# A change to a kernel

A Trainium2 kernel in raw Bass. Each change is traced through the code before it is run; then its result is given, and at the end why.

## The inputs

From the reference program:

~~~python
kernel_name = 'mk_dlrm_tower_d1_rec_r8_7775a5'
~~~

The reference program's inputs, by name, type and shape:

~~~text
r_dense_features: float32 [512, 128]
ids: int32 [512, 26]
tbl_0: float32 [125000, 128]
tbl_1: float32 [12500, 128]
tbl_2: float32 [12500, 128]
tbl_3: float32 [12500, 128]
tbl_4: float32 [1250, 128]
tbl_5: float32 [1250, 128]
tbl_6: float32 [1250, 128]
tbl_7: float32 [1250, 128]
tbl_8: float32 [1000, 128]
tbl_9: float32 [12500, 128]
tbl_10: float32 [1000, 128]
tbl_11: float32 [1000, 128]
tbl_12: float32 [1000, 128]
tbl_13: float32 [1250, 128]
tbl_14: float32 [12500, 128]
tbl_15: float32 [1250, 128]
tbl_16: float32 [1000, 128]
tbl_17: float32 [1250, 128]
tbl_18: float32 [1250, 128]
tbl_19: float32 [12500, 128]
tbl_20: float32 [12500, 128]
tbl_21: float32 [12500, 128]
tbl_22: float32 [1000, 128]
tbl_23: float32 [1000, 128]
tbl_24: float32 [1000, 128]
tbl_25: float32 [1000, 128]
W_top1: float32 [607, 512]
b_top1: float32 [512]
W_top2: float32 [512, 256]
b_top2: float32 [256]
W_top3: float32 [256, 1]
~~~

## The kernel

This version passes the check below.

~~~python
import concourse.bass as bass
from concourse import mybir
from contextlib import ExitStack
BATCH = 512
DIM = 128
TABLES = 26
FEATS = TABLES + 1
ROWS = 128
TILES = BATCH // ROWS
HID1, HID2 = 512, 256
PAIRS = FEATS * (FEATS - 1) // 2
PICKED = [8, 10, 11, 12, 16, 22]
PICKS = len(PICKED)
PICK_VOCAB = 1000
PICK_CHUNKS = 8
PICK_PARTS = PICK_VOCAB // PICK_CHUNKS
PIECES = 2
GATHERED = [i for i in range(TABLES) if i not in PICKED]
FIXED = 1 + PICKS
SLOTS = [0] + [i + 1 for i in PICKED] + [i + 1 for i in GATHERED]
RING = 4
GROUP_SIZES = [4, 4, 3, 3, 2, 2, 1, 1]
GROUPS = [range(sum(GROUP_SIZES[:g]), sum(GROUP_SIZES[:g + 1])) for g in range(len(GROUP_SIZES))]
PAIR_ROWS = FEATS - 1
BUNCH = 16
BUNCHES = ROWS // BUNCH
USES = len(GROUPS) + BUNCHES
assert sum(GROUP_SIZES) == len(GATHERED) and USES % RING == 0 and len(GROUPS) % RING == 0
GROUPS_AFTER_PICK = [(), (0,), (1,), (2,), (3,), (4, 5, 6, 7)]
QUADS, QUAD = 4, 32
CHUNKS = -(-PAIR_ROWS // QUADS)
H1_TILES = HID1 // 128
H2_TILES = HID2 // 128
def dlrm_tower(nc, dense, ids, ids_picked, tables, w_dense, w_pairs, b1, w2, b2, w3, out):
    fp32 = mybir.dt.float32
    fp32r = mybir.dt.float32r
    i32 = mybir.dt.int32
    ALU = mybir.AluOpType
    ACT = mybir.ActivationFunctionType
    ctx = ExitStack()
    with ctx:
        def sb(name, shape, dt=fp32):
            return ctx.enter_context(nc.sbuf_tensor(name, shape, dt))
        def bank(name):
            return ctx.enter_context(nc.psum_tensor(name, [128, 512], fp32))
        def sem(name):
            return ctx.enter_context(nc.semaphore(name))
        idx = sb("idx", [ROWS, TILES, TABLES], i32)
        emb = sb("emb", [ROWS, len(GATHERED), DIM])
        dense_sb = sb("dense_sb", [ROWS, TILES, DIM])
        fixedT = sb("fixedT", [DIM, FIXED, BATCH])
        embT = sb("embT", [DIM, ROWS, FEATS])
        pick_ids = sb("pick_ids", [PICK_PARTS, PICKS, BATCH], i32)
        vocab = sb("vocab", [PICK_PARTS, PICK_CHUNKS])
        one_hot = [sb(f"one_hot{b}", [PICK_PARTS, PICK_CHUNKS, BATCH], fp32r) for b in range(2)]
        table = sb("table", [PICK_PARTS, PICKS, PICK_CHUNKS * DIM])
        high = [sb(f"high{b}", [PICK_PARTS, PICK_CHUNKS * DIM], fp32r) for b in range(2)]
        low = [sb(f"low{b}", [PICK_PARTS, PICK_CHUNKS * DIM], fp32r) for b in range(2)]
        z = sb("z", [128, CHUNKS, ROWS])
        h1 = sb("h1", [128, H1_TILES, ROWS])
        h2 = sb("h2", [128, H2_TILES, ROWS])
        y = sb("y", [1, BATCH])
        wd_in2 = sb("wd_in2", [DIM, 2, HID1])
        wd_sb = sb("wd_sb", [DIM, HID1])
        wp_sb = sb("wp_sb", [128, CHUNKS, HID1])
        w2_sb = sb("w2_sb", [128, H1_TILES, HID2])
        w3_sb = sb("w3_sb", [128, H2_TILES])
        b1_sb = sb("b1_sb", [128, H1_TILES])
        b2_sb = sb("b2_sb", [128, H2_TILES])
        ident = sb("ident", [128, 128])
        ring = [bank(f"ring{b}") for b in range(RING)]
        ps_h1 = [bank(f"ps_h1{b}") for b in range(2)]
        ps_h2 = [bank(f"ps_h2{m}") for m in range(H2_TILES)]
        ps_y = ps_h2[0][0:1, ROWS:2 * ROWS]
        ps_pick = ps_h2
        ps_dense = ps_h1[0]
        idx0_in = sem("idx0_in")
        idx_in = sem("idx_in")
        dense_in = sem("dense_in")
        pick_ids_in = [sem(f"pick_ids_in{i}") for i in range(PICKS)]
        table_in = [sem(f"table_in{i}") for i in range(PICKS)]
        gathered = [sem(f"gathered{g}") for g in range(len(GROUPS))]
        wd_in = sem("wd_in")
        wp_in = sem("wp_in")
        w2_in = sem("w2_in")
        small_in = sem("small_in")
        ident_clear = sem("ident_clear")
        ident_ready = sem("ident_ready")
        vocab_ready = sem("vocab_ready")
        z_clear = sem("z_clear")
        wd_ready = sem("wd_ready")
        high_ready = sem("high_ready")
        low_ready = sem("low_ready")
        one_hot_ready = sem("one_hot_ready")
        picked = sem("picked")
        dense_turned = sem("dense_turned")
        pick_out = sem("pick_out")
        dense_out = sem("dense_out")
        fixed_placed = sem("fixed_placed")
        filled = sem("filled")
        emptied = [sem(f"emptied{b}") for b in range(RING)]
        h1_sum = sem("h1_sum")
        h1_ready = [sem(f"h1_ready{b}") for b in range(2)]
        h2_sum = sem("h2_sum")
        h2_ready = [sem(f"h2_ready{k}") for k in range(H2_TILES)]
        y_sum = sem("y_sum")
        y_ready = sem("y_ready")
        out_done = sem("out_done")
        block = ctx.enter_context(nc.Block())
        def group_use(t, g):
            return t * USES + g
        def bunch_use(t, i):
            return t * USES + len(GROUPS) + i
        def copy_group(eng, copy, t, g):
            eng.wait_ge(filled, group_use(t, g) + 1)
            k = len(GROUPS[g])
            src = ring[g % RING][:, 0:k * ROWS].rearrange("p (f s) -> p s f", f=k)
            first = FIXED + GROUPS[g][0]
            copy(embT[:, :, first:first + k], src).then_inc(emptied[g % RING], 1)
        def copy_bunch(eng, copy, t, i):
            eng.wait_ge(filled, bunch_use(t, i) + 1)
            src = ring[i % RING][0:PAIR_ROWS, 0:BUNCH * PAIR_ROWS].rearrange("p (s g) -> p g s", g=PAIR_ROWS)
            for j in range(QUADS):
                cols = src[:, j::QUADS, :]
                last = copy(z[QUAD * j:QUAD * j + PAIR_ROWS, 0:cols.shape[1], i * BUNCH:(i + 1) * BUNCH], cols)
            last.then_inc(emptied[i % RING], 1)
        @block.sync
        def _(sp):
            ids_v = ids.rearrange("(t p) f -> p t f", p=ROWS)
            sp.dma_start(idx[:, 0, :], ids_v[:, 0, :]).then_inc(idx0_in, 16)
            for i in range(PICKS):
                if i >= 2:
                    sp.wait_ge(high_ready, i - 1)
                if i:
                    sp.dma_start(pick_ids[:, i, :], ids_picked[i:i + 1, :].to_broadcast([PICK_PARTS, BATCH])
                                 ).then_inc(pick_ids_in[i], 16)
                    sp.dma_start(table[:, i, :], tables[PICKED[i]].rearrange("(p c) d -> p (c d)", c=PICK_CHUNKS)
                                 ).then_inc(table_in[i], 16)
                else:
                    sp.dma_start(dense_sb[:, :, :], dense.rearrange("(t p) d -> p t d", p=ROWS)
                                 ).then_inc(dense_in, 16)
            sp.dma_start(idx[:, 1:TILES, :], ids_v[:, 1:TILES, :]).then_inc(idx_in, 16)
            sp.dma_start(wd_in2[:, :, :], w_dense).then_inc(wd_in, 16)
            sp.wait_ge(high_ready, PICKS - 1)
            for q in range(CHUNKS):
                sp.dma_start(wp_sb[:, q, :], w_pairs[:, q, :]).then_inc(wp_in, 16)
            sp.dma_start(w2_sb[:, :, :], w2.rearrange("(k p) n -> p k n", p=128)).then_inc(w2_in, 16)
            sp.dma_start(w3_sb[:, :], w3).then_inc(small_in, 16)
            sp.dma_start(b1_sb[:, :], b1).then_inc(small_in, 16)
            sp.dma_start(b2_sb[:, :], b2).then_inc(small_in, 16)
            sp.wait_ge(y_ready, TILES)
            sp.dma_start(out.rearrange("b o -> o b"), y[:, :]).then_inc(out_done, 16)
            sp.wait_ge(out_done, 16)
        @block.gpsimd
        def _(pool):
            nc.gpsimd.memset(ident[:, :], 0.0).then_inc(ident_clear, 1)
            nc.gpsimd.iota(vocab[:, :], [[1, PICK_CHUNKS]], base=0, channel_multiplier=PICK_CHUNKS,
                           allow_small_or_imprecise_dtypes=True).then_inc(vocab_ready, 1)
            pool.wait_ge(ident_clear, 1)
            nc.gpsimd.affine_select(out=ident[:, :], in_=ident[:, :], compare_op=ALU.not_equal, fill=1.0,
                                    base=0, pattern=[[-1, 128]], channel_multiplier=1).then_inc(ident_ready, 1)
            nc.gpsimd.memset(z[:, :, :], 0.0).then_inc(z_clear, 1)
            pool.wait_ge(idx0_in, 16)
            for t in range(TILES):
                if t == 1:
                    pool.wait_ge(idx_in, 16)
                for g, feats in enumerate(GROUPS):
                    if t:
                        pool.wait_ge(filled, group_use(t - 1, g) + 1)
                    for k in feats:
                        i = GATHERED[k]
                        pool.indirect_dma_start(emb[:, k, :], None, tables[i],
                                                bass.IndirectOffsetOnAxis(idx[:, t, i:i + 1], 0)
                                                ).then_inc(gathered[g], 16)
        @block.tensor
        def _(pe):
            def transpose_group(t, g):
                if not (isinstance(t, int) and t == 0):
                    pe.wait_ge(gathered[g], (t + 1) * (16 * len(GROUPS[g])))
                    pe.wait_ge(emptied[g % RING], t * (USES // RING) + g // RING)
                else:
                    pe.wait_ge(gathered[g], 16 * len(GROUPS[g]))
                    if g >= RING:
                        pe.wait_ge(emptied[g % RING], g // RING)
                for n, k in enumerate(GROUPS[g]):
                    last = nc.tensor.transpose(ring[g % RING][:, n * ROWS:(n + 1) * ROWS], emb[:, k, :], ident[:, :])
                last.then_inc(filled, 1)
            def pick_table(i):
                pe.wait_ge(high_ready, i + 1)
                if i >= 2:
                    pe.wait_ge(pick_out, i - 1)
                for n, part in enumerate((high[i % 2], low[i % 2])):
                    if n:
                        pe.wait_ge(low_ready, i + 1)
                    for c in range(PICK_CHUNKS):
                        if n == 0:
                            pe.wait_ge(one_hot_ready, i * PICK_CHUNKS + c + 1)
                        last = nc.tensor.matmul(ps_pick[i % 2][:, :], part[:, c * DIM:(c + 1) * DIM],
                                                one_hot[i % 2][:, c, :], start=(c == 0 and n == 0),
                                                stop=(c == PICK_CHUNKS - 1 and n == 1))
                last.then_inc(picked, 1)
            def pair_products(t):
                pe.wait_ge(fixed_placed, t + 1)
                for b in range(RING):
                    pe.wait_ge(emptied[b], bunch_use(t, b) // RING if isinstance(t, int)
                               else t * (USES // RING) + len(GROUPS) // RING)
                for i in range(BUNCHES):
                    if i >= RING:
                        pe.wait_ge(emptied[i % RING], t * (USES // RING) + (len(GROUPS) + i) // RING)
                    for n in range(BUNCH):
                        s = i * BUNCH + n
                        last = nc.tensor.matmul(ring[i % RING][0:PAIR_ROWS, n * PAIR_ROWS:(n + 1) * PAIR_ROWS],
                                                embT[:, s, 0:PAIR_ROWS], embT[:, s, 1:FEATS], start=True, stop=True)
                    last.then_inc(filled, 1)
            def h1_out(n):
                return ps_h1[n // 2][:, (n % 2) * ROWS:(n % 2 + 1) * ROWS]
            def layer1_dense(t):
                pe.wait_ge(fixed_placed, t + 1)
                for n in range(H1_TILES):
                    nc.tensor.matmul(h1_out(n), wd_sb[:, n * 128:(n + 1) * 128], embT[:, :, 0],
                                     start=(n % 2 == 0), stop=False, skip_group_check=True)
            def layer1_pairs(t):
                for b in range(RING):
                    pe.wait_ge(emptied[b], (t + 1) * (USES // RING))
                for n in range(H1_TILES):
                    for q in range(CHUNKS):
                        last = nc.tensor.matmul(h1_out(n), wp_sb[:, q, n * 128:(n + 1) * 128], z[:, q, :],
                                                start=False, stop=(q == CHUNKS - 1), skip_group_check=True)
                    if n % 2:
                        last.then_inc(h1_sum, 1)
            def layer2(t):
                for b in range(2):
                    pe.wait_ge(h1_ready[b], t + 1)
                    for m in range(H2_TILES):
                        for k in (2 * b, 2 * b + 1):
                            last = nc.tensor.matmul(ps_h2[m][:, 0:ROWS], w2_sb[:, k, m * 128:(m + 1) * 128],
                                                    h1[:, k, :], start=(k == 0), stop=(k == H1_TILES - 1))
                        if b:
                            last.then_inc(h2_sum, 1)
            def layer3(t):
                for k in range(H2_TILES):
                    pe.wait_ge(h2_ready[k], t + 1)
                    last = nc.tensor.matmul(ps_y, w3_sb[:, k:k + 1], h2[:, k, :],
                                            start=(k == 0), stop=(k == H2_TILES - 1))
                last.then_inc(y_sum, 1)
            pe.wait_ge(ident_ready, 1)
            pe.wait_ge(dense_in, 16)
            for t in range(TILES):
                last = nc.tensor.transpose(ps_dense[:, t * ROWS:(t + 1) * ROWS], dense_sb[:, t, :], ident[:, :])
            last.then_inc(dense_turned, 1)
            for i in range(PICKS):
                pick_table(i)
                for g in GROUPS_AFTER_PICK[i]:
                    transpose_group(0, g)
            pe.wait_ge(wd_ready, 1)
            pe.wait_ge(wp_in, 16 * CHUNKS)
            pe.wait_ge(w2_in, 16)
            pe.wait_ge(small_in, 48)
            pe.wait_ge(dense_out, 1)
            layer1_dense(0)
            with pe.Fori(0, TILES - 1) as t:
                pair_products(t)
                for g in (0, 1):
                    transpose_group(t + 1, g)
                layer1_pairs(t)
                for g in (2, 3):
                    transpose_group(t + 1, g)
                layer2(t)
                for g in (4, 5):
                    transpose_group(t + 1, g)
                layer1_dense(t + 1)
                layer3(t)
                for g in (6, 7):
                    transpose_group(t + 1, g)
            pair_products(TILES - 1)
            layer1_pairs(TILES - 1)
            layer2(TILES - 1)
            layer3(TILES - 1)
        @block.vector
        def _(dve):
            dve.wait_ge(vocab_ready, 1)
            for i in range(PICKS):
                dve.wait_ge(pick_ids_in[i], 16)
                if i >= 2:
                    dve.wait_ge(picked, i - 1)
                for c in range(PICK_CHUNKS):
                    nc.vector.tensor_scalar(one_hot[i % 2][:, c, :], pick_ids[:, i, :], vocab[:, c:c + 1], None,
                                            ALU.is_equal).then_inc(one_hot_ready, 1)
                dve.wait_ge(high_ready, i + 1)
                nc.vector.tensor_tensor(low[i % 2][:, :], table[:, i, :], high[i % 2][:, :].bitcast(fp32),
                                        ALU.subtract).then_inc(low_ready, 1)
                if i:
                    for g in GROUPS_AFTER_PICK[i - 1]:
                        if g % 2 == 0:
                            copy_group(dve, nc.vector.tensor_copy, 0, g)
            dve.wait_ge(wd_in, 16)
            nc.vector.tensor_tensor(wd_sb[:, :], wd_in2[:, 0, :], wd_in2[:, 1, :], ALU.add).then_inc(wd_ready, 1)
            for g in GROUPS_AFTER_PICK[PICKS - 1]:
                if g % 2 == 0:
                    copy_group(dve, nc.vector.tensor_copy, 0, g)
            dve.wait_ge(z_clear, 1)
            dve.wait_ge(small_in, 48)
            def activate_h1(t):
                dve.wait_ge(h1_sum, t * 2 + 1)
                for n in (0, 1):
                    last = nc.vector.tensor_scalar(h1[:, n, :], ps_h1[0][:, n * ROWS:(n + 1) * ROWS],
                                                   b1_sb[:, n:n + 1], 0.0, ALU.add, ALU.max)
                last.then_inc(h1_ready[0], 1)
            def activate_h2(t):
                dve.wait_ge(h2_sum, t * H2_TILES + 1)
                nc.vector.tensor_scalar(h2[:, 0, :], ps_h2[0][:, 0:ROWS], b2_sb[:, 0:1], 0.0,
                                        ALU.add, ALU.max).then_inc(h2_ready[0], 1)
            def keep_y(t):
                dve.wait_ge(y_sum, t + 1)
                to = y[:, bass.ds(t * ROWS, ROWS)]
                nc.vector.tensor_copy(to, ps_y).then_inc(y_ready, 1)
            with dve.Fori(0, TILES - 1) as t:
                for i in range(0, BUNCHES, 2):
                    copy_bunch(dve, nc.vector.tensor_copy, t, i)
                copy_group(dve, nc.vector.tensor_copy, t + 1, 0)
                activate_h1(t)
                copy_group(dve, nc.vector.tensor_copy, t + 1, 2)
                activate_h2(t)
                copy_group(dve, nc.vector.tensor_copy, t + 1, 4)
                keep_y(t)
                copy_group(dve, nc.vector.tensor_copy, t + 1, 6)
            for i in range(0, BUNCHES, 2):
                copy_bunch(dve, nc.vector.tensor_copy, TILES - 1, i)
            activate_h1(TILES - 1)
            activate_h2(TILES - 1)
            keep_y(TILES - 1)
        @block.scalar
        def _(act):
            act.dma_start(pick_ids[:, 0, :], ids_picked[0:1, :].to_broadcast([PICK_PARTS, BATCH])
                          ).then_inc(pick_ids_in[0], 16)
            act.dma_start(table[:, 0, :], tables[PICKED[0]].rearrange("(p c) d -> p (c d)", c=PICK_CHUNKS)
                          ).then_inc(table_in[0], 16)
            def copy_pick(i):
                act.wait_ge(picked, i + 1)
                nc.scalar.copy(fixedT[:, 1 + i, :], ps_pick[i % 2][:, :]).then_inc(pick_out, 1)
            def place_fixed(t):
                nc.scalar.copy(embT[:, :, 0:FIXED],
                               fixedT[:, :, bass.ds(t * ROWS, ROWS)].rearrange("p f s -> p s f")
                               ).then_inc(fixed_placed, 1)
            for i in range(PICKS):
                act.wait_ge(table_in[i], 16)
                if i >= 2:
                    act.wait_ge(picked, i - 1)
                nc.scalar.copy(high[i % 2][:, :], table[:, i, :]).then_inc(high_ready, 1)
                if i == 1:
                    act.wait_ge(dense_turned, 1)
                    nc.scalar.copy(fixedT[:, 0, :], ps_dense[:, :]).then_inc(dense_out, 1)
                if i >= 1:
                    copy_pick(i - 1)
                    for g in GROUPS_AFTER_PICK[i - 1]:
                        if g % 2:
                            copy_group(act, nc.scalar.copy, 0, g)
            copy_pick(PICKS - 1)
            act.wait_ge(pick_out, PICKS)
            act.wait_ge(dense_out, 1)
            place_fixed(0)
            for g in GROUPS_AFTER_PICK[PICKS - 1]:
                if g % 2:
                    copy_group(act, nc.scalar.copy, 0, g)
            act.wait_ge(z_clear, 1)
            act.wait_ge(small_in, 48)
            def activate_h1(t):
                act.wait_ge(h1_sum, t * 2 + 2)
                for n in (2, 3):
                    last = nc.scalar.activation(h1[:, n, :], ps_h1[1][:, (n - 2) * ROWS:(n - 1) * ROWS],
                                                ACT.Relu, bias=b1_sb[:, n:n + 1])
                last.then_inc(h1_ready[1], 1)
            def activate_h2(t):
                act.wait_ge(h2_sum, t * H2_TILES + 2)
                nc.scalar.activation(h2[:, 1, :], ps_h2[1][:, 0:ROWS], ACT.Relu,
                                     bias=b2_sb[:, 1:2]).then_inc(h2_ready[1], 1)
            with act.Fori(0, TILES - 1) as t:
                for i in range(1, BUNCHES, 2):
                    copy_bunch(act, nc.scalar.copy, t, i)
                act.wait_ge(filled, group_use(t + 1, 0) + 1)
                place_fixed(t + 1)
                copy_group(act, nc.scalar.copy, t + 1, 1)
                activate_h1(t)
                copy_group(act, nc.scalar.copy, t + 1, 3)
                activate_h2(t)
                copy_group(act, nc.scalar.copy, t + 1, 5)
                copy_group(act, nc.scalar.copy, t + 1, 7)
            for i in range(1, BUNCHES, 2):
                copy_bunch(act, nc.scalar.copy, TILES - 1, i)
            activate_h1(TILES - 1)
            activate_h2(TILES - 1)
def lay_out(inputs):
    import numpy as np
    arrays = {"dense": inputs["r_dense_features"], "ids": inputs["ids"]}
    arrays["ids_picked"] = np.asarray(inputs["ids"])[:, PICKED].T
    for i in range(TABLES):
        arrays[f"tbl_{i}"] = inputs[f"tbl_{i}"]
    w1 = np.asarray(inputs["W_top1"])
    arrays["w_dense"] = np.stack([w1[:DIM], w1[DIM + PAIRS:]], axis=1)
    w_pairs = np.zeros((128, CHUNKS, HID1), w1.dtype)
    row = DIM
    for a in range(FEATS):
        for b in range(a + 1, FEATS):
            f, g = sorted((SLOTS.index(a), SLOTS.index(b)))
            q, j = divmod(g - 1, QUADS)
            w_pairs[QUAD * j + f, q] = w1[row]
            row += 1
    arrays["w_pairs"] = w_pairs
    arrays["b1"] = np.asarray(inputs["b_top1"]).reshape(H1_TILES, 128).T
    arrays["w2"] = inputs["W_top2"]
    arrays["b2"] = np.asarray(inputs["b_top2"]).reshape(H2_TILES, 128).T
    arrays["w3"] = np.asarray(inputs["W_top3"]).reshape(H2_TILES, 128).T
    return {name: np.ascontiguousarray(a) for name, a in arrays.items()}
def kernel(**inputs):
    import concourse.bacc as _bacc
    from concourse import mybir as _mybir
    from concourse.bass_utils import run_bass_kernel_spmd as _run
    nc = _bacc.Bacc("TRN2", target_bir_lowering=False, num_devices=1)
    arrays = lay_out(inputs)
    ap = {name: nc.dram_tensor(f"in_{name}", a.shape, _mybir.dt.from_np(a.dtype), kind="ExternalInput").ap()
          for name, a in arrays.items()}
    out = nc.dram_tensor("out_y", (BATCH, 1), _mybir.dt.float32, kind="ExternalOutput").ap()
    dlrm_tower(nc, ap["dense"], ap["ids"], ap["ids_picked"], [ap[f"tbl_{i}"] for i in range(TABLES)], ap["w_dense"], ap["w_pairs"],
               ap["b1"], ap["w2"], ap["b2"], ap["w3"], out)
    r = _run(nc, [{f"in_{name}": a for name, a in arrays.items()}], core_ids=[0])
    return r.results[0]["out_y"]
~~~

## The check

Each version is built for the chip and then run in the instruction-level simulator with its race detector on. The run must end, and the outputs must be finite and agree with the reference within bounds. A version can fail by a data race, a semaphore race, a deadlock, NaN or inf, wrong values, a read of memory that it has not written, or a refusal by the build. The simulator fills memory that was never written with NaN and refuses most reads of bytes that still belong to an earlier tile. The race detector takes semaphore waits and drains, with what follows from them, as order. Queue order serves between TensorE's matmuls and transposes, except in the row-tile case below; on another engine it does not order a compute instruction's write after an earlier compute instruction's read, whatever the distance. It also counts as data races, when nothing orders them, two engines on one PSUM bank and 32-partition quadrant, reads included; two matmuls from different row tiles of one tiling mode into one bank and quadrant; and two Pool instructions in which different Q7 cores both read or both write the same 16 partitions, the cores being counted from each operand's start partition. A wait on an engine's compute instruction covers its earlier compute instructions. Most reads of SBUF or PSUM bytes last written under another tensor's name are refused, padding included.

## Change 1, to the kernel above

~~~diff
--- before.py
+++ after.py
@@ -97,6 +97,7 @@
         pick_out = sem("pick_out")
         dense_out = sem("dense_out")
         fixed_placed = sem("fixed_placed")
+        first_placed = sem("first_placed")
         filled = sem("filled")
         emptied = [sem(f"emptied{b}") for b in range(RING)]
         h1_sum = sem("h1_sum")
@@ -131,6 +132,8 @@
             for i in range(PICKS):
                 if i >= 2:
                     sp.wait_ge(high_ready, i - 1)
+                if i == 2:
+                    sp.dma_start(wd_in2[:, :, :], w_dense).then_inc(wd_in, 16)
                 if i:
                     sp.dma_start(pick_ids[:, i, :], ids_picked[i:i + 1, :].to_broadcast([PICK_PARTS, BATCH])
                                  ).then_inc(pick_ids_in[i], 16)
@@ -140,7 +143,6 @@
                     sp.dma_start(dense_sb[:, :, :], dense.rearrange("(t p) d -> p t d", p=ROWS)
                                  ).then_inc(dense_in, 16)
             sp.dma_start(idx[:, 1:TILES, :], ids_v[:, 1:TILES, :]).then_inc(idx_in, 16)
-            sp.dma_start(wd_in2[:, :, :], w_dense).then_inc(wd_in, 16)
             sp.wait_ge(high_ready, PICKS - 1)
             for q in range(CHUNKS):
                 sp.dma_start(wp_sb[:, q, :], w_pairs[:, q, :]).then_inc(wp_in, 16)
@@ -201,6 +203,7 @@
                 last.then_inc(picked, 1)
             def pair_products(t):
                 pe.wait_ge(fixed_placed, t + 1)
+                pe.wait_ge(first_placed, 1)
                 for b in range(RING):
                     pe.wait_ge(emptied[b], bunch_use(t, b) // RING if isinstance(t, int)
                                else t * (USES // RING) + len(GROUPS) // RING)
@@ -215,9 +218,9 @@
             def h1_out(n):
                 return ps_h1[n // 2][:, (n % 2) * ROWS:(n % 2 + 1) * ROWS]
             def layer1_dense(t):
-                pe.wait_ge(fixed_placed, t + 1)
                 for n in range(H1_TILES):
-                    nc.tensor.matmul(h1_out(n), wd_sb[:, n * 128:(n + 1) * 128], embT[:, :, 0],
+                    nc.tensor.matmul(h1_out(n), wd_sb[:, n * 128:(n + 1) * 128],
+                                     fixedT[:, 0, bass.ds(t * ROWS, ROWS)],
                                      start=(n % 2 == 0), stop=False, skip_group_check=True)
             def layer1_pairs(t):
                 for b in range(RING):
@@ -250,14 +253,15 @@
             last.then_inc(dense_turned, 1)
             for i in range(PICKS):
                 pick_table(i)
+                if i == PICKS - 2:
+                    pe.wait_ge(wd_ready, 1)
+                    pe.wait_ge(dense_out, 1)
+                    layer1_dense(0)
                 for g in GROUPS_AFTER_PICK[i]:
                     transpose_group(0, g)
-            pe.wait_ge(wd_ready, 1)
             pe.wait_ge(wp_in, 16 * CHUNKS)
             pe.wait_ge(w2_in, 16)
             pe.wait_ge(small_in, 48)
-            pe.wait_ge(dense_out, 1)
-            layer1_dense(0)
             with pe.Fori(0, TILES - 1) as t:
                 pair_products(t)
                 for g in (0, 1):
@@ -280,6 +284,10 @@
         def _(dve):
             dve.wait_ge(vocab_ready, 1)
             for i in range(PICKS):
+                if i == PICKS - 1:
+                    dve.wait_ge(wd_in, 16)
+                    nc.vector.tensor_tensor(wd_sb[:, :], wd_in2[:, 0, :], wd_in2[:, 1, :],
+                                            ALU.add).then_inc(wd_ready, 1)
                 dve.wait_ge(pick_ids_in[i], 16)
                 if i >= 2:
                     dve.wait_ge(picked, i - 1)
@@ -289,16 +297,6 @@
                 dve.wait_ge(high_ready, i + 1)
                 nc.vector.tensor_tensor(low[i % 2][:, :], table[:, i, :], high[i % 2][:, :].bitcast(fp32),
                                         ALU.subtract).then_inc(low_ready, 1)
-                if i:
-                    for g in GROUPS_AFTER_PICK[i - 1]:
-                        if g % 2 == 0:
-                            copy_group(dve, nc.vector.tensor_copy, 0, g)
-            dve.wait_ge(wd_in, 16)
-            nc.vector.tensor_tensor(wd_sb[:, :], wd_in2[:, 0, :], wd_in2[:, 1, :], ALU.add).then_inc(wd_ready, 1)
-            for g in GROUPS_AFTER_PICK[PICKS - 1]:
-                if g % 2 == 0:
-                    copy_group(dve, nc.vector.tensor_copy, 0, g)
-            dve.wait_ge(z_clear, 1)
             dve.wait_ge(small_in, 48)
             def activate_h1(t):
                 dve.wait_ge(h1_sum, t * 2 + 1)
@@ -353,15 +351,17 @@
                 if i >= 1:
                     copy_pick(i - 1)
                     for g in GROUPS_AFTER_PICK[i - 1]:
-                        if g % 2:
-                            copy_group(act, nc.scalar.copy, 0, g)
+                        copy_group(act, nc.scalar.copy, 0, g)
+            act.wait_ge(pick_out, PICKS - 1)
+            act.wait_ge(dense_out, 1)
+            nc.scalar.copy(embT[:, :, 0:PICKS], fixedT[:, 0:PICKS, 0:ROWS].rearrange("p f s -> p s f")
+                           ).then_inc(first_placed, 1)
+            act.wait_ge(picked, PICKS)
+            nc.scalar.copy(embT[:, :, PICKS], ps_pick[(PICKS - 1) % 2][:, 0:ROWS]).then_inc(fixed_placed, 1)
+            for g in GROUPS_AFTER_PICK[PICKS - 1]:
+                copy_group(act, nc.scalar.copy, 0, g)
             copy_pick(PICKS - 1)
             act.wait_ge(pick_out, PICKS)
-            act.wait_ge(dense_out, 1)
-            place_fixed(0)
-            for g in GROUPS_AFTER_PICK[PICKS - 1]:
-                if g % 2:
-                    copy_group(act, nc.scalar.copy, 0, g)
             act.wait_ge(z_clear, 1)
             act.wait_ge(small_in, 48)
             def activate_h1(t):
~~~

### Trace

1. Hunks, in order.
- New semaphore `first_placed`.
- SP: the `wd_in2` load moves to trip i == 2, after `sp.wait_ge(high_ready, 1)`.
- PE `pair_products`: adds `pe.wait_ge(first_placed, 1)`.
- PE `layer1_dense`: the moving operand changes from `embT[:, :, 0]` to `fixedT[:, 0, bass.ds(t * ROWS, ROWS)]`, and the `fixed_placed` wait goes.
- PE setup: `layer1_dense(0)` runs after `pick_table(4)`, behind `wd_ready` and `dense_out`.
- DVE: the `wd_sb` sum moves to the head of i == 5; all tile-0 group copies and `dve.wait_ge(z_clear, 1)` disappear.
- ACT: takes all eight tile-0 group copies, places slots 0..5 from `fixedT` and slot 6 from `ps_pick[1]`, and does `copy_pick(5)` afterwards.

2. Setup counts. Does the early `wd_ready` wait deadlock? PE reaches it after `pick_table(4)`. DVE issues the sum after `low(4)`, needing `wd_in` 16. SP issued that load after `high_ready` 1, which ACT gives at i=0 from its own table DMA. DVE needs nothing from PE before the sum beyond pick 4's inputs. The increment arrives, and `dve.wait_ge(wd_in, 16)` orders the read of `wd_in2`.

3. Is `layer1_dense(0)` safe in its banks? It writes `ps_h1[0]`, which is also `ps_dense`, and `ps_h1[1]`. ACT's read of `ps_dense` increments `dense_out`, and PE waits for it; the same wait covers the write of `fixedT[:, 0, :]`. `start=(n % 2 == 0)` clears the bank's bits at n=0 and n=2, so n=1 and n=3 overwrite. Picks use `ps_h2` and transposes use `ring`, so nothing touches these banks until `layer1_pairs(0)`. fp32 from SBUF is legal for both operands.

4. `layer1_dense(t+1)` in the loop: columns are 128, 256, 384 for t = 0, 1, 2, inside 512. It overwrites `ps_h1` after `layer2(t)` waited `h1_ready[0]` and `h1_ready[1]` at t+1, after both activations' reads. The dropped `fixed_placed` wait guarded `embT`, which is no longer read. `fixedT` slot 0 is written only once.

5. Group copies on ACT. `SLOTS` has FIXED = 7; the group copies write 7 and up. Group 0..3 copies sit at ACT trips i = 2..5, each waiting `filled` 1..4. PE fills group 3 after pick 4 and `layer1_dense(0)`, while ACT has already issued high(5) and copy_pick(4). Groups 4..7 fill after pick 5: g=4 needs `emptied[0]` 1, given by ACT's group-0 copy; g=7 needs `emptied[3]` 1, given at trip i=5. No cycle. Each `emptied[b]` then stands at 2, which is what `len(GROUPS) // RING` = 2 asks in `pair_products(0)`.

6. Placement. `act.wait_ge(pick_out, PICKS - 1)` = 5 covers picks 0..4, slots 1..5; `dense_out` covers slot 0. `embT[:, :, 0:6]` takes those six. Slot 6 is pick 5, in `ps_pick[5 % 2]`, behind `picked` 6. `pair_products` waits for both increments. Values match `SLOTS`.

7. Can `layer2(0)` overwrite `ps_h2[1]` while the late `copy_pick(5)` reads it? `fixed_placed` no longer implies `pick_out` 6. Before layer 2, `layer1_pairs(0)` waits `emptied[1]` and `emptied[3]` at 4, which need ACT's bunches 1, 3, 5, 7. ACT issues those after `act.wait_ge(pick_out, PICKS)`. Ordered, and `place_fixed(1)` reads slot 6 of `fixedT` behind the same wait.

8. `place_fixed(t+1)` and the loop's group copies write `embT` after `filled` 17 at t=0, which PE gives after all its pair products. DVE's first write of `embT`, group 0 of tile 1, follows `filled` 17, and PE had waited `emptied` 2 from ACT's tile-0 copies. The handover of those slots from ACT to DVE is ordered.

9. The removed `dve.wait_ge(z_clear, 1)`. Pool writes all of `z` with `nc.gpsimd.memset(z[:, :, :], 0.0).then_inc(z_clear, 1)`. DVE's first write is `copy_bunch(0, 0)`: `z[0:26, 0:7, 0:16]`, then rows 32, 64 and 96, behind only `filled` 9. What else reaches the memset? `vocab_ready` is incremented by the iota before it. `ident_ready` belongs to the affine_select, also before it. `wd_in`, `small_in` and the `pick_ids_in` family come from SP and ACT DMAs.

10. Does `filled` 9 bring it through ACT? PE's `pair_products(0)` waits `fixed_placed` 1, `first_placed` 1 and each `emptied[b]` 2. ACT gives all of these before its own `act.wait_ge(z_clear, 1)`, which now comes after the eight group copies and `copy_pick(5)`. Bunch 2 waits `filled` 11 and adds no ACT bunch. So ACT's wait does not precede DVE's first writes.

11. Does it come through the gathers? `filled` follows `gathered[g]`, incremented by DMAs that Pool issues after the memset. Pool waits only `idx0_in` between them, never `z_clear`. The increments are posted by the SDMA engines when gathered rows land and are not completions of a Pool engine instruction. The Trainium skill's GPSIMD reference says consecutive Pool instructions are no barrier between Q7 cores: a core starts the next instruction while others still write. Descriptor generation, on a pair of cores, is therefore not taken here to show the memset's share on the others complete. Pool's next waits, on `filled`, come at t=1 and order nothing backwards. The chain has no completion edge from the memset to DVE.

12. Effect: the memset of 896 elements per partition probably finishes long before `filled` 9, so values would likely be right; the missing order remains. PE's read of `z` is ordered after ACT's z_clear through `emptied[1]`, so only the DVE writes lack it.

13. Weighing. Steps 2 to 8 close on printed waits, including the riskiest bank reuse in step 7. Step 9 leaves a write-after-write on `z` between Pool and DVE with no wait on either route. The one doubt is whether a Pool-issued gather's completion is credited with covering the earlier memset; the stated rule covers waits on an engine's instruction, and this increment is a DMA's. The forecast is a data race on `z` at DVE's first bunch copy.

Verdict before the run: it fails with a data race (chance of passing: 27 in 100).

### Result

The version failed with a data race.

~~~text
RaceCondition: Single-core race (core 0)
WRITE(z) without proper synchronization with prior op WRITE(z) which is Pool instruction #9, but this WRITE is only synchronized with Pool instructions through #8.
Prior Instruction I-93 :  PL Memset out=[dt.float32@z_set:[[896, 128], [1, 896]]] mode=Const constant=0  update:S[z_clear]++1
Current Instruction I-1098 : DVE TensorCopy wait:S[filled]>=R[DVE_tmp_1095] out=[dt.float32@z_set:[[896, 26], [128, 7], [1, 16]]] in=[dt.float32@ring0_set:[[512, 26], [4, 7], [26, 16]]] 
~~~

## Trying a fix

Step 9 found it. DVE I-1098 is `copy_bunch(0, 0)` writing `z` behind only `filled`; Pool I-93, Pool instruction #9, is the memset. DVE is synchronized through #8. The deleted `dve.wait_ge(z_clear, 1)` must return before the loop; ACT still has its own wait.

~~~diff
--- before.py
+++ after.py
@@ -298,4 +298,5 @@
                 nc.vector.tensor_tensor(low[i % 2][:, :], table[:, i, :], high[i % 2][:, :].bitcast(fp32),
                                         ALU.subtract).then_inc(low_ready, 1)
+            dve.wait_ge(z_clear, 1)
             dve.wait_ge(small_in, 48)
             def activate_h1(t):
~~~

The restored wait puts the memset's completion before every DVE write of `z`. It cannot deadlock: Pool reaches the memset after waiting only for its own `ident_clear`. No count changes. A hidden later fault is the remaining risk, but the late `copy_pick(5)`, the `ps_h1` reuse and the moved embedding copies are ordered through `emptied`, `h1_ready` and `filled`. A pass is expected. Chance of passing: 93 in 100.

The patched version passed the check.

The run confirms that the one restored line cures the fault: the memset's completion now precedes DVE's writes of `z`, and nothing of the change's moved loads, placements or copies is given up. No other deleted wait needs to return. The pass covers the check only, since the patched version was not run on a chip, and the run tested the change's hunks together, so none is proven alone.

## Why change 1 failed

The check's rule decides: order comes from semaphore waits and drains, with what follows from them. Before the change DVE's own `dve.wait_ge(z_clear, 1)` protected these writes.

Whether the order is missing on a chip too is not shown. The Trainium skill's architecture overview calls unsynchronised access to one memory a real hazard, and a late memset would overwrite pair products with zeros. The memset likely finishes long before the first bunch, so actual harm is unclear (not run).

The trace in hindsight. The forecast was right. Steps 9 and 10 decided it. The doubt that step 13 names is settled for this check: the gathers' `gathered[g]` increments do not cover the memset.

Step 12 says "only the DVE writes lack it", which is too wide. Bunches 0, 2 and 4 lack it. Bunch 6 waits `filled` 15, and PE gives that after bunch 5, for which it waited `emptied[1]` 3 from ACT's bunch 1, behind ACT's `z_clear` wait.

Step 2 says DVE needs "nothing from PE" beyond pick 4's inputs, yet DVE also waits `picked` 3 at i=4. PE gives it after pick 2, so no deadlock follows.

Step 11 calls the waits on `filled` Pool's next ones. At t=1 Pool first waits `idx_in` 16, an SP load's increment, which does not order the memset either.

To carry over. When a block of copies is moved from one engine to another, list each wait deleted beside it and trace whether the first later read or write that it guarded on the old engine still has a completion edge from that wait's producer; a wait on another engine helps only if it precedes the increments this engine relies on.
